# A change to a kernel

A Trainium2 kernel in raw Bass. Each change is traced through the code before it is run; then its result is given, and at the end why.

## The inputs

From the reference program:

~~~python
kernel_name = 'mk_adj_preln_d1_adj_256_28811c'
_drawn_inputs = setup_inputs
def setup_inputs(seed: int = 0):
    np.random.seed(seed)
    _w = jnp.asarray
    def _rec_inputs():
        import jax
        import jax.numpy as jnp
        _gk = jax.random.key(seed)
        x = -0.0005207 + 1.001 * jax.random.normal(jax.random.fold_in(_gk, 1), (8192, 256), jnp.float32)
        _w = (1.0 + jnp.arange(8192, dtype=jnp.float32)) ** -0.5
        _w = _w / _w.mean()
        _pij = jnp.clip(0.000488281 * _w[:, None] * _w[None, :], 0.0, 1.0)
        _a = jax.random.uniform(jax.random.fold_in(_gk, 2), (8192, 8192)) < _pij
        adj = _a.astype(jnp.int32)
        return x, adj
    x, adj = _rec_inputs()
    def _L0_gnn_setup():
        import jax, jax.numpy as jnp
        import numpy as np
        N, IN_DIM, OUT_DIM = (8192, 256, 256)
        NEG_INF = -1000000000.0
        key = jax.random.key(seed)
        k1, k2, k3, k4 = jax.random.split(key, 4)
        X = jax.random.normal(k1, (N, IN_DIM), dtype=jnp.float32)
        A = jax.random.randint(k2, (N, N), 0, 2).astype(jnp.int32)
        W_fc = jax.random.normal(k3, (IN_DIM, OUT_DIM), dtype=jnp.float32) * (1.0 / np.sqrt(IN_DIM))
        b_fc = jnp.zeros((OUT_DIM,), dtype=jnp.float32)
        w_att = jax.random.normal(k4, (2 * OUT_DIM,), dtype=jnp.float32) * (1.0 / np.sqrt(2 * OUT_DIM))
        b_att = jnp.zeros((), dtype=jnp.float32)
        return {'X': X, 'A': A, 'W_fc': W_fc, 'b_fc': b_fc, 'w_att': w_att, 'b_att': b_att}
    _L0_gnn_all = _L0_gnn_setup()
    _L0_gnn_in = {k: v for k, v in _L0_gnn_all.items() if k in ('W_fc', 'b_fc', 'w_att', 'b_att', )}
    del _L0_gnn_all
    return {
        "x": x,
        "adj": adj,
        "L0_gnn_W_fc": _L0_gnn_in["W_fc"],
        "L0_gnn_b_fc": _L0_gnn_in["b_fc"],
        "L0_gnn_w_att": _L0_gnn_in["w_att"],
        "L0_gnn_b_att": _L0_gnn_in["b_att"],
    }
def setup_inputs(seed=0):
    import zlib
    import numpy as np
    out = dict(_drawn_inputs(seed))
    spreads = {'L0_gnn_b_fc': (0.0, 0.1)}
    factors = {}
    for name, (base, spread) in spreads.items():
        noise = np.random.default_rng([zlib.crc32(name.encode()), seed]).standard_normal(out[name].shape)
        drawn = base * np.exp(spread * noise) if base else spread * noise
        out[name] = jnp.asarray(drawn.astype(out[name].dtype))
    for name, factor in factors.items():
        out[name] = (out[name] * factor).astype(out[name].dtype)
    return out
~~~

## The kernel

This version passes the check below. Parts that the changes do not touch are left out, as marked.

~~~python
from contextlib import ExitStack
import concourse.bass as bass
from concourse import mybir
ALU = mybir.AluOpType
ACT = mybir.ActivationFunctionType
AX = mybir.AxisListType
F32, F16, I32 = mybir.dt.float32, mybir.dt.float16, mybir.dt.int32
F8, BF16 = mybir.dt.float8e4, mybir.dt.bfloat16
P = 128
N = 8192
D = 256
NT = N // P
KH = D // P
LN_EPS = 1e-5
NV = D + 1
NE = D + 2
PITCH = 264
HIGH = PITCH
GT = 4
NG = NT // GT
DC = GT // 2
Q = 4
QP = P // Q
F = P // QP
CW = N // Q
PACK = 4
CWORDS = CW // PACK
PAIRS = NT // 2
QUARTER_ORDER = (0, 2, 1, 3)
RAW_TILES = 4
RAW = RAW_TILES * F
AHEAD = 6
RING = 4
UNROLL = 8
FIRST_ROWS = 3
PAIRS_G = GT // 2
STATS_AFTER = {0: (1,), 1: (2,), 2: (3,), 3: (4, 5), 4: (6,), 5: (7, 8), 6: (9,), 7: (10,), 9: (11,), 11: (12,), 12: (13,), 13: (14,), 14: (15,)}
EARLY_STEPS = [0] * 7 + [2, 3, 2, 3, 1, 1, 1, 1, 3]
LAST_PIECE = 12
PIECES = [(0, 2), (2, 4)] + [(t, t + 4) for t in range(4, NT - LAST_PIECE, 4)] + [(NT - LAST_PIECE, NT)]
SHIFT = 8
TOP = 32768.0
TINY = 1e-20
RSTD_STEPS = 5
EPI_STEPS = 7
NEG_INF = -1e9
MAX_SPREAD = 6.0
MAX_DEPTH = 1e8
MIN_G, MAX_G = 1e-12, 1e15
GEN_STEPS = 7
def build(nc, x, adj, w_fc, b_fc, w_att, b_att, scratch, out):
    with ExitStack() as ctx:
        def sb(name, shape, dt=F32):
            return ctx.enter_context(nc.sbuf_tensor(name, shape, dt))
        def sem(name):
            return ctx.enter_context(nc.semaphore(name))
# ... lines 57 to 61 left out
        mean_var = sb("mean_var", [P, NG, GT, 2])
        neg_mean = sb("neg_mean", [P, NG, GT - DC])
        std = sb("std", [P, NT])
        rstd = sb("rstd", [P, NT])
        var_eps = sb("var_eps", [P, GT])
        newton = sb("newton", [P, GT])
        y_t = sb("y_t", [P, 2, 2 * D])
        w_ext = sb("w_ext", [P, KH, NE])
        wa_b = sb("wa_b", [P, 2 * D])
        b_all = sb("b_all", [P, D])
        g_part = sb("g_part", [P, GT, D])
        ident = sb("ident", [P, P])
        ones_n = sb("ones_n", [P, P])
# ... lines 75 to 77 left out
        g_bound = sb("g_bound", [P, 1])
# ... lines 79 to 85 left out
        row_shift = sb("row_shift", [P, 1])
        checks = sb("checks", [P, 4])
        direct = sb("direct", [P, 1], I32)
# ... lines 89 to 96 left out
        late = sb("late", [P, 3 * GT, D])
        g_ext = g_mem[:, SHIFT:]
# ... lines 99 to 108 left out
        g_sum, g_mean = late[:, 10], late[:, 11]
# ... lines 110 to 116 left out
        gen_turned = y_t[:, :, 0:P]
        row_max, neg_row_max = den, lonely
        acc = ctx.enter_context(nc.psum_tensor("acc", [P, RING, 512], F32))
        turn_acc = ctx.enter_context(nc.psum_tensor("turn_acc", [P, 2, 512], F32))
        side_acc = ctx.enter_context(nc.psum_tensor("side_acc", [P, 2, 512], F32))
        g_acc = acc
        extremes_all = side_acc[:, 1, D:D + 3]
# ... lines 124 to 139 left out
        var_ready = sem("var_ready")
        std_ready = sem("std_ready")
        rstd_step = sem("rstd_step")
        neg_mean_ready = sem("neg_mean_ready")
        y_dve = sem("y_dve")
        y_act = sem("y_act")
        yt_psum = sem("yt_psum")
        yt_ready = sem("yt_ready")
        g_psum = sem("g_psum")
        g_ready = sem("g_ready")
        part_sum = sem("part_sum")
        g_sum_ready = sem("g_sum_ready")
        g_mean_psum = sem("g_mean_psum")
        g_mean_ready = sem("g_mean_ready")
# ... lines 154 to 156 left out
        extremes_all_ready = sem("extremes_all_ready")
        neg_m_ready = sem("neg_m_ready")
# ... lines 159 to 163 left out
        masked = sem("masked")
# ... lines 165 to 168 left out
        shift_step = sem("shift_step")
        check_step = sem("check_step")
# ... lines 171 to 190 left out
        def load_tile(i, slot):
            for q in QUARTER_ORDER:
                nc.gpsimd.dma_start(raw[q * QP:(q + 1) * QP, F * slot:F * (slot + 1)], adj_quarters[i, q]).then_inc(raw_in[slot], 16)
        def wait(eng, s, count):
            if not isinstance(count, int) or count > 0:
                eng.wait_ge(s, count)
# ... lines 197 to 247 left out
        def _(pool):
            nc.gpsimd.memset(ident[:], 0.0).then_inc(ident_ready, 1)
            pool.wait_ge(ident_ready, 1)
            nc.gpsimd.affine_select(out=ident[:], in_=ident[:], compare_op=ALU.not_equal, fill=1.0, base=0,
                                    pattern=[[-1, P]], channel_multiplier=1).then_inc(ident_ready, 1)
            pool.wait_ge(x_in[NG - 1], 16)
            for i in range(RAW_TILES):
                load_tile(i, i)
            pool.wait_ge(g_ready, GT)
            nc.gpsimd.tensor_copy(g_part[:], g_ext[:, 0:GT, 0:D]).then_inc(part_sum, 1)
            def add_group(g):
                pool.wait_ge(g_ready, GT * (g + 1))
                pool.wait_ge(part_sum, g)
                nc.gpsimd.tensor_tensor(g_part[:], g_part[:], g_ext[:, bass.ds(g * GT, GT), 0:D], ALU.add).then_inc(part_sum, 1)
            with pool.Fori(1, 7) as g:
                add_group(g)
            pool.wait_ge(masked, F)
            load_tile(RAW_TILES, 0)
            with pool.Fori(7, 12) as g:
                add_group(g)
            pool.wait_ge(masked, 2 * F)
            load_tile(RAW_TILES + 1, 1)
            with pool.Fori(12, NG) as g:
                add_group(g)
            pool.wait_ge(part_sum, NG)
            nc.gpsimd.tensor_tensor(g_part[:, 0:2], g_part[:, 0:2], g_part[:, 2:4], ALU.add).then_inc(part_sum, 1)
            pool.wait_ge(part_sum, NG + 1)
            nc.gpsimd.tensor_tensor(g_sum, g_part[:, 0], g_part[:, 1], ALU.add).then_inc(g_sum_ready, 1)
            def next_tile(i, slot):
                pool.wait_ge(masked, F * (i - RAW_TILES + 1))
                load_tile(i, slot)
            with pool.If(is_direct(pool) > 0):
# ... lines 280 to 285 left out
        def _(pe):
            pe.wait_ge(ident_ready, 2)
            def turn(w, m):
                q = 2 * PAIRS_G * w + m
                g, k = 2 * w + m // PAIRS_G, m // PAIRS_G % 2
                if m % PAIRS_G == 0:
                    pe.wait_ge(y_dve, DC * (g + 1))
                else:
                    pe.wait_ge(y_act, (GT - DC) * (g + 1))
                wait(pe, yt_ready, q - 1)
                for n in range(2):
                    for h in range(KH):
                        mm = nc.tensor.transpose(turn_acc[:, m % 2, n * D + h * P:n * D + (h + 1) * P],
                                                 y[:, k, m % PAIRS_G * 2 + n, h * P:(h + 1) * P], ident[:])
                mm.then_inc(yt_psum, 1)
            def times_w(w, m):
                q = 2 * PAIRS_G * w + m
                pe.wait_ge(yt_ready, q + 1)
                for n in range(2):
                    t = 2 * q + n
                    wait(pe, g_ready, t - GT + 1)
                    for h in range(KH):
                        mm = nc.tensor.matmul(g_acc[:, (2 * m + n) % GT, 0:NE], y_t[:, m % 2, n * D + h * P:n * D + (h + 1) * P], w_ext[:, h],
                                              start=(h == 0), stop=(h == KH - 1))
                    mm.then_inc(g_psum, 1)
            def two_groups(w, last=False):
                for m in range(2 * PAIRS_G):
                    if not (last and m == 2 * PAIRS_G - 1):
                        turn(w, m + 1)
                    times_w(w, m)
            turn(0, 0)
            pe.wait_ge(w_ready, 1)
            two_groups(0)
            pe.wait_ge(w_sq_ready, 1)
            pe.wait_ge(consts, 2)
            for k in range(KH):
                mm = nc.tensor.matmul(side_acc[:, 0, 0:D], ones_n[:], w_sq[:, k], start=(k == 0), stop=(k == KH - 1))
            mm.then_inc(norms_psum, 1)
            with pe.Fori(1, NG // 2 - 1) as w:
                two_groups(w)
            two_groups(NG // 2 - 1, last=True)
            pe.wait_ge(extremes_ready, 3)
            nc.tensor.transpose(side_acc[0:3, 0, 0:P], extremes[:], ident[:]).then_inc(extremes_turned, 1)
            pe.wait_ge(max_step, 2)
            nc.tensor.matmul(extremes_all, ones_n[0:3, :], max_diag[:], start=True, stop=True).then_inc(extremes_all_ready, 1)
            def products(bank, slot, t):
                turned_t = at[:, slot, t // PACK, :, t % PACK]
                def low_product():
                    return nc.tensor.matmul(acc[:, bank, 0:D], turned_t, low[:, t], start=False, stop=False)
                def high_product():
                    return nc.tensor.matmul(acc[:, bank, 0:D + 2], turned_t, high_e[:, t], start=(t == 0), stop=(t == NT - 1))
                if t == 0:
                    high_product()
                    return low_product()
                low_product()
                return high_product()
            def direct_products():
                pe.wait_ge(es_ready, 3)
                for first, end in PIECES:
                    pe.wait_ge(lo_dve, end)
                    for row in range(FIRST_ROWS):
                        if first == 0:
                            pe.wait_ge(transposed, F * (row + 1))
                        for t in range(first, end):
                            mm = products(row, row, t)
                        if end == NT:
                            mm.then_inc(summed, 1)
                    if end == NT - LAST_PIECE:
                        pe.wait_ge(g_sum_ready, 1)
                        nc.tensor.matmul(side_acc[:, 1, 0:D], ones_n[:], g_sum, start=True, stop=True).then_inc(g_mean_psum, 1)
                def row_tile(i, bank, slot):
                    pe.wait_ge(transposed, F * (i + 1))
                    wait(pe, out_ready, i - RING + 1)
                    pe.nop(nofuse=True)
                    for t in range(NT):
                        mm = products(bank, slot, t)
                    mm.then_inc(summed, 1)
# ... lines 363 to 389 left out
        def _(act):
# ... lines 391 to 394 left out
            act.wait_ge(consts, 2)
            def deviation(g):
                act.wait_ge(var_ready, GT * (g + 1))
                nc.scalar.activation(std[:, bass.ds(GT * g, GT)], mean_var[:, bass.ds(g, 1), :, 1], ACT.Sqrt, bias=eps[:, 0:1]).then_inc(std_ready, 1)
            def centre(g, k, n):
                act.wait_ge(neg_mean_ready, g + 1)
                wait(act, yt_psum, PAIRS_G * (g - 1))
                nc.scalar.activation(y[:, k, n], g_ext[:, bass.ds(GT * g + n, 1), 0:D], ACT.Relu,
                                     bias=neg_mean[:, bass.ds(g, 1), n - DC:n - DC + 1]).then_inc(y_act, 1)
            def turned_y(q, slot):
                act.wait_ge(yt_psum, q + 1)
                wait(act, g_psum, 2 * (q - 1))
                nc.scalar.activation(y_t[:, slot], turn_acc[:, slot], ACT.Copy).then_inc(yt_ready, 1)
            def scaled_g(g, n):
                act.wait_ge(g_psum, GT * g + n + 1)
                act.wait_ge(rstd_step, RSTD_STEPS * (g + 1))
                nc.scalar.activation(g_ext[:, GT * g + n, 0:NE], g_acc[:, n, 0:NE], ACT.Copy, scale=rstd[:, bass.ds(GT * g + n, 1)]).then_inc(g_ready, 1)
            def group(w, k, last=False):
                g = 2 * w + k
                turned_y(PAIRS_G * g, 0)
                if not last:
                    deviation(g + 1)
                scaled_g(g - 1, 2)
                scaled_g(g - 1, 3)
                if not last:
                    centre(g + 1, 1 - k, 2)
                turned_y(PAIRS_G * g + 1, 1)
                scaled_g(g, 0)
                scaled_g(g, 1)
                if not last:
                    centre(g + 1, 1 - k, 3)
            deviation(0)
            centre(0, 0, 2)
            centre(0, 0, 3)
            turned_y(0, 0)
            turned_y(1, 1)
            deviation(1)
            centre(1, 1, 2)
            centre(1, 1, 3)
            scaled_g(0, 0)
            scaled_g(0, 1)
            group(0, 1)
            with act.Fori(1, 3) as w:
                for k in range(2):
                    group(w, k)
            for k in range(2):
                group(3, k)
            act.wait_ge(norm_max, 1)
            nc.scalar.activation(w_norm[:], w_norm_sq[:], ACT.Sqrt, scale=float(D * N)).then_inc(norm_root, 1)
            with act.Fori(4, NG // 2 - 1) as w:
                for k in range(2):
                    group(w, k)
            group(NG // 2 - 1, 0)
            group(NG // 2 - 1, 1, last=True)
            for n in range(2, GT):
                scaled_g(NG - 1, n)
            act.preload_act_table(ACT.Exp)
            act.wait_ge(neg_m_ready, 1)
            nc.scalar.activation(e[:], g_ext[:, :, D], ACT.Exp, bias=neg_m[:, 0:1]).then_inc(e_ready, 1)
            def high_part(w, n):
                t = UNROLL * w + n
                wait(act, lo_dve, t - SHIFT + 1)
                nc.scalar.activation(high[:, t], g_ext[:, t, 0:D], ACT.Copy, scale=es[:, bass.ds(t, 1)]).then_inc(hi_ready, 1)
# ... lines 458 to 460 left out
            def direct_parts():
                with act.Fori(1, NT // UNROLL) as w:
                    act.wait_ge(part_sum, 2 * w)
                    for n in range(UNROLL):
                        high_part(w, n)
                act.wait_ge(g_mean_psum, 1)
                nc.scalar.activation(g_mean, side_acc[:, 1, 0:D], ACT.Copy).then_inc(g_mean_ready, 1)
            def general_exponentials():
                def row_tile(w):
# ... lines 470 to 483 left out
        def _(dve):
            nc.vector.memset(ones_n[:], 1.0 / N).then_inc(consts, 1)
            nc.vector.memset(eps[:], LN_EPS).then_inc(consts, 1)
            def statistics(g, n):
                nc.vector.bn_stats(stats[:, n], g_ext[:, GT * g + n, 0:D]).then_inc(stats_done, 1)
            def aggregate(g, n):
                nc.vector.bn_aggr(mean_var[:, g, n], stats[:, n]).then_inc(var_ready, 1)
            def newton_step(g, step):
                group_rstd = rstd[:, GT * g:GT * (g + 1)]
                if step == 0:
                    dve.wait_ge(std_ready, g + 1)
                    nc.vector.reciprocal(group_rstd, std[:, GT * g:GT * (g + 1)]).then_inc(rstd_step, 1)
                if step == 1:
                    dve.wait_ge(rstd_step, RSTD_STEPS * g + 1)
                    nc.vector.tensor_tensor(newton[:], group_rstd, group_rstd, ALU.mult).then_inc(rstd_step, 1)
                    nc.vector.tensor_scalar(var_eps[:], mean_var[:, g, :, 1], LN_EPS, None, ALU.add).then_inc(rstd_step, 1)
                if step == 2:
                    dve.wait_ge(rstd_step, RSTD_STEPS * g + 3)
                    nc.vector.scalar_tensor_tensor(newton[:], newton[:], -0.5, var_eps[:], ALU.mult, ALU.mult).then_inc(rstd_step, 1)
                if step == 3:
                    dve.wait_ge(rstd_step, RSTD_STEPS * g + 4)
                    nc.vector.scalar_tensor_tensor(group_rstd, newton[:], 1.5, group_rstd, ALU.add, ALU.mult).then_inc(rstd_step, 1)
            def group_statistics(g, newton_of=None):
                if g == 0:
                    dve.wait_ge(x_first_in, 16)
                else:
                    dve.wait_ge(x_in[g], 16)
                for n in range(GT + 1):
                    if g == 0 and n == DC:
                        dve.wait_ge(x_in[0], 16)
                    if n < GT:
                        statistics(g, n)
                        if newton_of is not None:
                            newton_step(newton_of, n)
                    if n > 0:
                        dve.wait_ge(stats_done, GT * g + n)
                        aggregate(g, n - 1)
                dve.wait_ge(var_ready, GT * (g + 1))
                nc.vector.tensor_scalar(neg_mean[:, g], mean_var[:, g, DC:GT, 0], -1.0, None, ALU.mult).then_inc(neg_mean_ready, 1)
            def centre(g):
                dve.wait_ge(var_ready, GT * (g + 1))
                wait(dve, yt_psum, PAIRS_G * (g - 1))
                for n in range(DC):
                    nc.vector.tensor_scalar(y[:, g % 2, n], g_ext[:, GT * g + n, 0:D], mean_var[:, g, n, 0:1], 0.0,
                                            ALU.subtract, ALU.max).then_inc(y_dve, 1)
            def weights():
                dve.wait_ge(weights_in, 32)
                for j, half in ((0, 1), (1, 0)):
                    for k in range(KH):
                        last = nc.vector.tensor_tensor_reduce(out=w_prod[:, j, k], in0=w_ext[:, k, 0:D],
                                                              in1=wa_b[:, half * D:(half + 1) * D],
                                                              scale=1.0, scalar=0.0, op0=ALU.mult, op1=ALU.add,
                                                              accum_out=w_ext[:, k, D + j:D + j + 1])
                last.then_inc(w_ready, 1)
            def squares():
                nc.vector.tensor_tensor(w_sq, w_ext[:, :, 0:D], w_ext[:, :, 0:D], ALU.mult).then_inc(w_sq_ready, 1)
            def shift():
                dve.wait_ge(w_ready, 1)
                dve.wait_ge(biases_in, 32)
                for j in range(2):
                    nc.vector.tensor_tensor_reduce(out=w_prod[:, j, 0], in0=b_all[:], in1=wa_b[:, j * D:(j + 1) * D],
                                                   scale=1.0, scalar=0.0, op0=ALU.mult, op1=ALU.add,
                                                   accum_out=shift_terms[:, 1 + j:2 + j]).then_inc(shift_step, 1)
                dve.wait_ge(shift_step, 2)
                nc.vector.tensor_reduce(row_shift[:], shift_terms[:], AX.X, ALU.add).then_inc(shift_step, 1)
            def largest_norm():
                dve.wait_ge(norms_psum, 1)
                nc.vector.tensor_reduce(w_norm_sq[:], side_acc[:, 0, 0:D], AX.X, ALU.max).then_inc(norm_max, 1)
            def bound():
                dve.wait_ge(norm_root, 1)
                nc.vector.tensor_scalar(g_bound[:], w_norm[:], TINY, None, ALU.max).then_inc(bound_step, 1)
                dve.wait_ge(bound_step, 1)
                nc.vector.reciprocal(inv_bound[:], g_bound[:]).then_inc(bound_step, 1)
                dve.wait_ge(bound_step, 2)
                nc.vector.tensor_scalar(e_scale[:], inv_bound[:], TOP, None, ALU.mult).then_inc(bound_step, 1)
            def make_mask(i, f, slot, use):
                dve.wait_ge(raw_in[slot], 16 * Q * use)
                wait(dve, transposed, F * (i - 1) + f + 1)
                dve.nop(nofuse=True)
                nc.vector.tensor_scalar(mask[:, f], raw[:, F * slot + f], 0.0, None, ALU.is_gt, saturate=False).then_inc(masked, 1)
            def transpose_mask(i, slot, f):
                dve.wait_ge(masked, F * i + f + 1)
                wait(dve, summed, i - RING + 1)
                nc.vector.transpose(turned[:, slot, :, f], words[:, f]).then_inc(transposed, 1)
            def first_masks(j):
                i, f = j // (2 * F), j % F
                if j // F % 2 == 0:
                    make_mask(i, f, i, 1)
                else:
                    transpose_mask(i, i, f)
            group_statistics(0)
            centre(0)
            weights()
            group_statistics(1, newton_of=0)
            centre(1)
            squares()
            shift()
            group_statistics(2, newton_of=1)
            done = 0
            for g in range(2, NG):
                centre(g)
                ahead = STATS_AFTER.get(g, ())
                for k, later in enumerate(ahead):
                    group_statistics(later, newton_of=g if k == 0 else None)
# ... lines 588 to 591 left out
                for j in range(EARLY_STEPS[g]):
                    if not ahead:
                        newton_step(g, j)
                    first_masks(done + j)
                if not ahead:
                    for step in range(EARLY_STEPS[g], GT):
                        newton_step(g, step)
                done += EARLY_STEPS[g]
            dve.wait_ge(g_ready, NT)
            nc.vector.tensor_reduce(extremes[:, 0:1], g_ext[:, :, D], AX.X, ALU.max).then_inc(extremes_ready, 1)
            nc.vector.tensor_reduce(least[:], g_ext[:, :, D:NE].rearrange("p t c -> p c t"), AX.X, ALU.min).then_inc(extremes_ready, 1)
            dve.wait_ge(extremes_ready, 2)
            nc.vector.tensor_scalar(extremes[:, 1:3], least[:], -1.0, None, ALU.mult).then_inc(extremes_ready, 1)
# ... lines 605 to 609 left out
            dve.wait_ge(extremes_all_ready, 1)
            nc.vector.tensor_scalar(neg_m[:], extremes_all[:, 0:1], -1.0, None, ALU.mult).then_inc(neg_m_ready, 1)
            spread, depth = checks[:, 0:1], checks[:, 1:2]
            nc.vector.tensor_scalar(spread, extremes_all[:, 0:1], extremes_all[:, 1:2], MAX_SPREAD, ALU.add, ALU.is_le).then_inc(check_step, 1)
            dve.wait_ge(bound_step, 3)
            dve.wait_ge(e_ready, 1)
            nc.vector.tensor_scalar(es[:], e[:], e_scale[:, 0:1], None, ALU.mult).then_inc(es_ready, 1)
            nc.vector.tensor_scalar(e_high, e[:], TOP, None, ALU.mult).then_inc(es_ready, 1)
            dve.wait_ge(es_ready, 2)
            nc.vector.scalar_tensor_tensor(e_low, e[:], TOP, e_high, ALU.mult, ALU.subtract).then_inc(es_ready, 1)
            dve.wait_ge(shift_step, 3)
            nc.vector.scalar_tensor_tensor(depth, extremes_all[:, 1:2], extremes_all[:, 2:3], row_shift[:],
                                           ALU.add, ALU.subtract).then_inc(check_step, 1)
            dve.wait_ge(check_step, 2)
            nc.vector.tensor_scalar(depth, depth, MAX_DEPTH, None, ALU.is_le).then_inc(check_step, 1)
            nc.vector.tensor_scalar(checks[:, 2:3], g_bound[:], MIN_G, None, ALU.is_ge).then_inc(check_step, 1)
            nc.vector.tensor_scalar(checks[:, 3:4], g_bound[:], MAX_G, None, ALU.is_le).then_inc(check_step, 1)
            dve.wait_ge(check_step, 5)
            nc.vector.tensor_reduce(direct[:], checks[:], AX.X, ALU.min).then_inc(check_step, 1)
            def low_part(t):
                dve.wait_ge(hi_ready, t + 1)
                nc.vector.scalar_tensor_tensor(low[:, t], g_ext[:, t, 0:D], es[:, bass.ds(t, 1)], high[:, t],
                                               ALU.mult, ALU.subtract).then_inc(lo_dve, 1)
            def epilogue(w, n):
# ... lines 634 to 641 left out
                dve.wait_ge(epi_step, EPI_STEPS * i + 4)
                nc.vector.tensor_scalar(den[:], den[:], inv_bound[:, 0:1], None, ALU.mult).then_inc(epi_step, 1)
                dve.wait_ge(epi_step, EPI_STEPS * i + 5)
                nc.vector.reciprocal(rden[:], den[:]).then_inc(epi_step, 1)
                nc.vector.scalar_tensor_tensor(base, g_mean, lonely[:, 0:1], shifted, ALU.mult, ALU.add).then_inc(epi_step, 1)
                dve.wait_ge(epi_step, EPI_STEPS * i + 7)
                wait(dve, stored[n], 16 * w)
                nc.vector.scalar_tensor_tensor(y_out[:, n], acc[:, n, 0:D], rden[:, 0:1], base,
                                               ALU.mult, ALU.add).then_inc(out_ready, 1)
            def ring(w):
                for n in range(RING):
                    i = RING * w + n
                    for f in range(F):
                        make_mask(i, f, n, w + 1)
                    epilogue(w - 1, n)
                    for f in range(F):
                        transpose_mask(i, n, f)
# ... lines 659 to 664 left out
            def direct_rows():
# ... lines 666 to 671 left out
                dve.wait_ge(g_mean_ready, 1)
# ... lines 673 to 714 left out
_INS = ["x", "adj", "L0_gnn_W_fc", "L0_gnn_b_fc", "L0_gnn_w_att", "L0_gnn_b_att"]
def kernel(**inputs):
# ... lines 717 to 721 left out
    for name in _INS:
# ... lines 723 to 726 left out
        args.append(nc.dram_tensor(name, a.shape, mybir.dt.from_np(a.dtype), kind="ExternalInput").ap())
    args.append(nc.dram_tensor("scratch", (N,), F32, kind="Internal").ap())
    args.append(nc.dram_tensor("out", (N, D), F32, kind="ExternalOutput").ap())
# ... lines 730 to 733 left out
~~~

## The check

Each version is built for the chip and then run in the instruction-level simulator with its race detector on. The run must end, and the outputs must be finite and agree with the reference within bounds. A version can fail by a data race, a semaphore race, a deadlock, NaN or inf, wrong values, a read of memory that it has not written, or a refusal by the build. The simulator fills memory that was never written with NaN and refuses most reads of bytes that still belong to an earlier tile.

## Change 1, to the kernel above

~~~diff
--- before.py
+++ after.py
@@ -33,9 +33,9 @@
 RING = 4
 UNROLL = 8
 FIRST_ROWS = 3
-PAIRS_G = GT // 2
-STATS_AFTER = {0: (1,), 1: (2,), 2: (3,), 3: (4, 5), 4: (6,), 5: (7, 8), 6: (9,), 7: (10,), 9: (11,), 11: (12,), 12: (13,), 13: (14,), 14: (15,)}
-EARLY_STEPS = [0] * 7 + [2, 3, 2, 3, 1, 1, 1, 1, 3]
+JOIN = 16
+STATS_BEFORE = {1: (2,), 2: (3,), 3: (4,), 4: (5,), 5: (6, 7), 6: (8,), 7: (9, 10), 8: (11, 12), 10: (13,), 11: (14,), 12: (15,)}
+EARLY_STEPS = [0] * 9 + [3, 2, 2, 2, 4, 4, 4]
 LAST_PIECE = 12
 PIECES = [(0, 2), (2, 4)] + [(t, t + 4) for t in range(4, NT - LAST_PIECE, 4)] + [(NT - LAST_PIECE, NT)]
 SHIFT = 8
@@ -61,15 +61,16 @@
         stats = sb("stats", [P, GT, 6])
         mean_var = sb("mean_var", [P, NG, GT, 2])
         neg_mean = sb("neg_mean", [P, NG, GT - DC])
+        y_sums = sb("y_sums", [P, KH, NG])
+        y_sum = sb("y_sum", [P, KH])
         std = sb("std", [P, NT])
         rstd = sb("rstd", [P, NT])
-        var_eps = sb("var_eps", [P, GT])
-        newton = sb("newton", [P, GT])
-        y_t = sb("y_t", [P, 2, 2 * D])
+        newton = sb("newton", [P, 2, GT])
+        y_t = sb("y_t", [P, 2, KH, GT * P])
         w_ext = sb("w_ext", [P, KH, NE])
         wa_b = sb("wa_b", [P, 2 * D])
         b_all = sb("b_all", [P, D])
-        g_part = sb("g_part", [P, GT, D])
+        mean_rows = sb("mean_rows", [P, KH, P])
         ident = sb("ident", [P, P])
         ones_n = sb("ones_n", [P, P])
         eps = sb("eps", [P, 1])
@@ -94,7 +95,7 @@
         rden = sb("rden", [P, 1])
         lonely = sb("lonely", [P, 1])
         e_sums = sb("e_sums", [P, 2])
-        late = sb("late", [P, 3 * GT, D])
+        late = sb("late", [P, 3 * GT - 1, D])
         g_ext = g_mem[:, SHIFT:]
         slots = g_mem[:].rearrange("p t c -> p (t c)").bitcast(F16).rearrange("p (t c) -> p t c", c=2 * PITCH)
         low, high = slots[:, :, 0:D], slots[:, :, HIGH:HIGH + D]
@@ -106,7 +107,7 @@
         x_res, y_out = late[:, 0:RING], late[:, RING:2 * RING]
         shifted = late[:, 8]
         base = late[:, 9]
-        g_sum, g_mean = late[:, 10], late[:, 11]
+        g_mean = late[:, 10]
         w_work = turned[:, RING - 1].rearrange("p t f b -> p (t f b)").bitcast(F32).rearrange("p (j k d) -> p j k d", j=4, k=KH)
         w_prod, w_sq = w_work[:, 0:2], w_work[:, 2]
         gen_adj = raw[:, 0:2 * F].rearrange("p f c -> p (f c)").bitcast(I32)
@@ -114,7 +115,7 @@
         gen_scores = raw[:, 2 * F:RAW].rearrange("p f c -> p (f c)").bitcast(F32)
         gen_blocks = gen_scores.rearrange("p (a t) -> p t a", t=NT)
         gen_s_dst = turned[:].rearrange("p h t f b -> p (h t f b)").bitcast(F32)
-        gen_turned = y_t[:, :, 0:P]
+        gen_turned = y_t[:, :, 0, 0:P]
         row_max, neg_row_max = den, lonely
         acc = ctx.enter_context(nc.psum_tensor("acc", [P, RING, 512], F32))
         turn_acc = ctx.enter_context(nc.psum_tensor("turn_acc", [P, 2, 512], F32))
@@ -140,15 +141,14 @@
         var_ready = sem("var_ready")
         std_ready = sem("std_ready")
         rstd_step = sem("rstd_step")
-        neg_mean_ready = sem("neg_mean_ready")
         y_dve = sem("y_dve")
         y_act = sem("y_act")
         yt_psum = sem("yt_psum")
         yt_ready = sem("yt_ready")
         g_psum = sem("g_psum")
         g_ready = sem("g_ready")
-        part_sum = sem("part_sum")
-        g_sum_ready = sem("g_sum_ready")
+        y_sum_step = sem("y_sum_step")
+        mean_rows_ready = sem("mean_rows_ready")
         g_mean_psum = sem("g_mean_psum")
         g_mean_ready = sem("g_mean_ready")
         extremes_ready = sem("extremes_ready")
@@ -253,26 +253,9 @@
             pool.wait_ge(x_in[NG - 1], 16)
             for i in range(RAW_TILES):
                 load_tile(i, i)
-            pool.wait_ge(g_ready, GT)
-            nc.gpsimd.tensor_copy(g_part[:], g_ext[:, 0:GT, 0:D]).then_inc(part_sum, 1)
-            def add_group(g):
-                pool.wait_ge(g_ready, GT * (g + 1))
-                pool.wait_ge(part_sum, g)
-                nc.gpsimd.tensor_tensor(g_part[:], g_part[:], g_ext[:, bass.ds(g * GT, GT), 0:D], ALU.add).then_inc(part_sum, 1)
-            with pool.Fori(1, 7) as g:
-                add_group(g)
-            pool.wait_ge(masked, F)
-            load_tile(RAW_TILES, 0)
-            with pool.Fori(7, 12) as g:
-                add_group(g)
-            pool.wait_ge(masked, 2 * F)
-            load_tile(RAW_TILES + 1, 1)
-            with pool.Fori(12, NG) as g:
-                add_group(g)
-            pool.wait_ge(part_sum, NG)
-            nc.gpsimd.tensor_tensor(g_part[:, 0:2], g_part[:, 0:2], g_part[:, 2:4], ALU.add).then_inc(part_sum, 1)
-            pool.wait_ge(part_sum, NG + 1)
-            nc.gpsimd.tensor_tensor(g_sum, g_part[:, 0], g_part[:, 1], ALU.add).then_inc(g_sum_ready, 1)
+            for i in range(RAW_TILES, AHEAD):
+                pool.wait_ge(masked, F * (i - RAW_TILES + 1))
+                load_tile(i, i % RAW_TILES)
             def next_tile(i, slot):
                 pool.wait_ge(masked, F * (i - RAW_TILES + 1))
                 load_tile(i, slot)
@@ -285,49 +268,47 @@
         @block.tensor
         def _(pe):
             pe.wait_ge(ident_ready, 2)
-            def turn(w, m):
-                q = 2 * PAIRS_G * w + m
-                g, k = 2 * w + m // PAIRS_G, m // PAIRS_G % 2
-                if m % PAIRS_G == 0:
-                    pe.wait_ge(y_dve, DC * (g + 1))
-                else:
-                    pe.wait_ge(y_act, (GT - DC) * (g + 1))
-                wait(pe, yt_ready, q - 1)
-                for n in range(2):
+            def turn(g, k):
+                pe.wait_ge(y_dve, DC * (g + 1))
+                pe.wait_ge(y_act, (GT - DC) * (g + 1))
+                wait(pe, yt_ready, KH * g)
+                for h in range(KH):
+                    for n in range(GT):
+                        mm = nc.tensor.transpose(turn_acc[:, h, n * P:(n + 1) * P], y[:, k, n, h * P:(h + 1) * P], ident[:])
+                    mm.then_inc(yt_psum, 1)
+            def times_w(g, k):
+                pe.wait_ge(yt_ready, KH * (g + 1))
+                for n in range(GT):
+                    wait(pe, g_ready, GT * (g - 1) + n + 1 + (n + 1) % 2)
                     for h in range(KH):
-                        mm = nc.tensor.transpose(turn_acc[:, m % 2, n * D + h * P:n * D + (h + 1) * P],
-                                                 y[:, k, m % PAIRS_G * 2 + n, h * P:(h + 1) * P], ident[:])
-                mm.then_inc(yt_psum, 1)
-            def times_w(w, m):
-                q = 2 * PAIRS_G * w + m
-                pe.wait_ge(yt_ready, q + 1)
-                for n in range(2):
-                    t = 2 * q + n
-                    wait(pe, g_ready, t - GT + 1)
-                    for h in range(KH):
-                        mm = nc.tensor.matmul(g_acc[:, (2 * m + n) % GT, 0:NE], y_t[:, m % 2, n * D + h * P:n * D + (h + 1) * P], w_ext[:, h],
+                        mm = nc.tensor.matmul(g_acc[:, n, 0:NE], y_t[:, k, h, n * P:(n + 1) * P], w_ext[:, h],
                                               start=(h == 0), stop=(h == KH - 1))
                     mm.then_inc(g_psum, 1)
-            def two_groups(w, last=False):
-                for m in range(2 * PAIRS_G):
-                    if not (last and m == 2 * PAIRS_G - 1):
-                        turn(w, m + 1)
-                    times_w(w, m)
             turn(0, 0)
             pe.wait_ge(w_ready, 1)
-            two_groups(0)
+            for g in range(2):
+                turn(g + 1, (g + 1) % 2)
+                times_w(g, g)
             pe.wait_ge(w_sq_ready, 1)
             pe.wait_ge(consts, 2)
             for k in range(KH):
                 mm = nc.tensor.matmul(side_acc[:, 0, 0:D], ones_n[:], w_sq[:, k], start=(k == 0), stop=(k == KH - 1))
             mm.then_inc(norms_psum, 1)
             with pe.Fori(1, NG // 2 - 1) as w:
-                two_groups(w)
-            two_groups(NG // 2 - 1, last=True)
+                for k in range(2):
+                    turn(2 * w + k + 1, 1 - k)
+                    times_w(2 * w + k, k)
+            turn(NG - 1, 1)
+            times_w(NG - 2, 0)
+            times_w(NG - 1, 1)
             pe.wait_ge(extremes_ready, 3)
             nc.tensor.transpose(side_acc[0:3, 0, 0:P], extremes[:], ident[:]).then_inc(extremes_turned, 1)
             pe.wait_ge(max_step, 2)
             nc.tensor.matmul(extremes_all, ones_n[0:3, :], max_diag[:], start=True, stop=True).then_inc(extremes_all_ready, 1)
+            pe.wait_ge(mean_rows_ready, KH)
+            for h in range(KH):
+                mm = nc.tensor.matmul(side_acc[:, 1, 0:D], mean_rows[:, h], w_ext[:, h, 0:D], start=(h == 0), stop=(h == KH - 1))
+            mm.then_inc(g_mean_psum, 1)
             def products(bank, slot, t):
                 turned_t = at[:, slot, t // PACK, :, t % PACK]
                 def low_product():
@@ -343,16 +324,17 @@
                 pe.wait_ge(es_ready, 3)
                 for first, end in PIECES:
                     pe.wait_ge(lo_dve, end)
-                    for row in range(FIRST_ROWS):
+                    for row in range(FIRST_ROWS if end >= JOIN else FIRST_ROWS - 1):
                         if first == 0:
                             pe.wait_ge(transposed, F * (row + 1))
-                        for t in range(first, end):
+                        begin = first
+                        if end == JOIN and row == FIRST_ROWS - 1:
+                            pe.wait_ge(transposed, F * FIRST_ROWS)
+                            begin = 0
+                        for t in range(begin, end):
                             mm = products(row, row, t)
                         if end == NT:
                             mm.then_inc(summed, 1)
-                    if end == NT - LAST_PIECE:
-                        pe.wait_ge(g_sum_ready, 1)
-                        nc.tensor.matmul(side_acc[:, 1, 0:D], ones_n[:], g_sum, start=True, stop=True).then_inc(g_mean_psum, 1)
                 def row_tile(i, bank, slot):
                     pe.wait_ge(transposed, F * (i + 1))
                     wait(pe, out_ready, i - RING + 1)
@@ -397,57 +379,56 @@
                 act.wait_ge(var_ready, GT * (g + 1))
                 nc.scalar.activation(std[:, bass.ds(GT * g, GT)], mean_var[:, bass.ds(g, 1), :, 1], ACT.Sqrt, bias=eps[:, 0:1]).then_inc(std_ready, 1)
             def centre(g, k, n):
-                act.wait_ge(neg_mean_ready, g + 1)
-                wait(act, yt_psum, PAIRS_G * (g - 1))
+                act.wait_ge(rstd_step, RSTD_STEPS * (g + 1))
+                wait(act, yt_psum, KH * (g - 1))
                 nc.scalar.activation(y[:, k, n], g_ext[:, bass.ds(GT * g + n, 1), 0:D], ACT.Relu,
-                                     bias=neg_mean[:, bass.ds(g, 1), n - DC:n - DC + 1]).then_inc(y_act, 1)
-            def turned_y(q, slot):
-                act.wait_ge(yt_psum, q + 1)
-                wait(act, g_psum, 2 * (q - 1))
-                nc.scalar.activation(y_t[:, slot], turn_acc[:, slot], ACT.Copy).then_inc(yt_ready, 1)
-            def scaled_g(g, n):
-                act.wait_ge(g_psum, GT * g + n + 1)
-                act.wait_ge(rstd_step, RSTD_STEPS * (g + 1))
-                nc.scalar.activation(g_ext[:, GT * g + n, 0:NE], g_acc[:, n, 0:NE], ACT.Copy, scale=rstd[:, bass.ds(GT * g + n, 1)]).then_inc(g_ready, 1)
-            def group(w, k, last=False):
-                g = 2 * w + k
-                turned_y(PAIRS_G * g, 0)
-                if not last:
-                    deviation(g + 1)
-                scaled_g(g - 1, 2)
-                scaled_g(g - 1, 3)
-                if not last:
-                    centre(g + 1, 1 - k, 2)
-                turned_y(PAIRS_G * g + 1, 1)
-                scaled_g(g, 0)
-                scaled_g(g, 1)
-                if not last:
-                    centre(g + 1, 1 - k, 3)
+                                     bias=neg_mean[:, bass.ds(g, 1), n - DC:n - DC + 1], scale=rstd[:, bass.ds(GT * g + n, 1)]).then_inc(y_act, 1)
+            def turned_y(g, k):
+                for h in range(KH):
+                    act.wait_ge(yt_psum, KH * g + h + 1)
+                    wait(act, g_psum, GT * (g - 1))
+                    nc.scalar.activation(y_t[:, k, h], turn_acc[:, h], ACT.Relu, accum_out=y_sums[:, h, bass.ds(g, 1)]).then_inc(yt_ready, 1)
+            def stored_g(g, m):
+                act.wait_ge(g_psum, GT * g + 2 * m + 2)
+                nc.scalar.activation(g_ext[:, bass.ds(GT * g + 2 * m, 2), 0:NE], g_acc[:, 2 * m:2 * m + 2, 0:NE], ACT.Copy).then_inc(g_ready, 2)
             deviation(0)
-            centre(0, 0, 2)
-            centre(0, 0, 3)
+            for n in range(DC, GT):
+                centre(0, 0, n)
+            deviation(1)
             turned_y(0, 0)
+            for n in range(DC, GT):
+                centre(1, 1, n)
             turned_y(1, 1)
-            deviation(1)
-            centre(1, 1, 2)
-            centre(1, 1, 3)
-            scaled_g(0, 0)
-            scaled_g(0, 1)
-            group(0, 1)
+            stored_g(0, 0)
+            deviation(2)
+            stored_g(0, 1)
+            for n in range(DC, GT):
+                centre(2, 0, n)
+            deviation(3)
+            def group(g, k, centred=True, deviated=True):
+                turned_y(g + 1, 1 - k)
+                if deviated:
+                    deviation(g + 3)
+                if centred:
+                    centre(g + 2, k, 2)
+                stored_g(g, 0)
+                if centred:
+                    centre(g + 2, k, 3)
+                stored_g(g, 1)
+            group(1, 1)
             with act.Fori(1, 3) as w:
                 for k in range(2):
-                    group(w, k)
-            for k in range(2):
-                group(3, k)
+                    group(2 * w + k, k)
             act.wait_ge(norm_max, 1)
             nc.scalar.activation(w_norm[:], w_norm_sq[:], ACT.Sqrt, scale=float(D * N)).then_inc(norm_root, 1)
-            with act.Fori(4, NG // 2 - 1) as w:
+            with act.Fori(3, NG // 2 - 2) as w:
                 for k in range(2):
-                    group(w, k)
-            group(NG // 2 - 1, 0)
-            group(NG // 2 - 1, 1, last=True)
-            for n in range(2, GT):
-                scaled_g(NG - 1, n)
+                    group(2 * w + k, k)
+            group(NG - 4, 0)
+            group(NG - 3, 1, deviated=False)
+            group(NG - 2, 0, centred=False, deviated=False)
+            stored_g(NG - 1, 0)
+            stored_g(NG - 1, 1)
             act.preload_act_table(ACT.Exp)
             act.wait_ge(neg_m_ready, 1)
             nc.scalar.activation(e[:], g_ext[:, :, D], ACT.Exp, bias=neg_m[:, 0:1]).then_inc(e_ready, 1)
@@ -460,7 +441,6 @@
                 high_part(0, n)
             def direct_parts():
                 with act.Fori(1, NT // UNROLL) as w:
-                    act.wait_ge(part_sum, 2 * w)
                     for n in range(UNROLL):
                         high_part(w, n)
                 act.wait_ge(g_mean_psum, 1)
@@ -489,20 +469,23 @@
             def aggregate(g, n):
                 nc.vector.bn_aggr(mean_var[:, g, n], stats[:, n]).then_inc(var_ready, 1)
             def newton_step(g, step):
-                group_rstd = rstd[:, GT * g:GT * (g + 1)]
+                group_rstd, half, mean, var = rstd[:, GT * g:GT * (g + 1)], newton[:, g % 2], mean_var[:, g, :, 0], mean_var[:, g, :, 1]
                 if step == 0:
                     dve.wait_ge(std_ready, g + 1)
                     nc.vector.reciprocal(group_rstd, std[:, GT * g:GT * (g + 1)]).then_inc(rstd_step, 1)
                 if step == 1:
                     dve.wait_ge(rstd_step, RSTD_STEPS * g + 1)
-                    nc.vector.tensor_tensor(newton[:], group_rstd, group_rstd, ALU.mult).then_inc(rstd_step, 1)
-                    nc.vector.tensor_scalar(var_eps[:], mean_var[:, g, :, 1], LN_EPS, None, ALU.add).then_inc(rstd_step, 1)
+                    nc.vector.scalar_tensor_tensor(half, var, LN_EPS, group_rstd, ALU.add, ALU.mult).then_inc(rstd_step, 1)
                 if step == 2:
+                    dve.wait_ge(rstd_step, RSTD_STEPS * g + 2)
+                    nc.vector.scalar_tensor_tensor(half, half, -0.5, group_rstd, ALU.mult, ALU.mult).then_inc(rstd_step, 1)
+                if step == 3:
                     dve.wait_ge(rstd_step, RSTD_STEPS * g + 3)
-                    nc.vector.scalar_tensor_tensor(newton[:], newton[:], -0.5, var_eps[:], ALU.mult, ALU.mult).then_inc(rstd_step, 1)
-                if step == 3:
+                    nc.vector.scalar_tensor_tensor(group_rstd, half, 1.5, group_rstd, ALU.add, ALU.mult).then_inc(rstd_step, 1)
+                if step == 4:
                     dve.wait_ge(rstd_step, RSTD_STEPS * g + 4)
-                    nc.vector.scalar_tensor_tensor(group_rstd, newton[:], 1.5, group_rstd, ALU.add, ALU.mult).then_inc(rstd_step, 1)
+                    nc.vector.scalar_tensor_tensor(neg_mean[:, g], mean[:, DC:GT], -1.0, rstd[:, GT * g + DC:GT * (g + 1)],
+                                                   ALU.mult, ALU.mult).then_inc(rstd_step, 1)
             def group_statistics(g, newton_of=None):
                 if g == 0:
                     dve.wait_ge(x_first_in, 16)
@@ -513,19 +496,18 @@
                         dve.wait_ge(x_in[0], 16)
                     if n < GT:
                         statistics(g, n)
-                        if newton_of is not None:
-                            newton_step(newton_of, n)
+                    if newton_of is not None:
+                        newton_step(newton_of, n)
                     if n > 0:
                         dve.wait_ge(stats_done, GT * g + n)
                         aggregate(g, n - 1)
-                dve.wait_ge(var_ready, GT * (g + 1))
-                nc.vector.tensor_scalar(neg_mean[:, g], mean_var[:, g, DC:GT, 0], -1.0, None, ALU.mult).then_inc(neg_mean_ready, 1)
             def centre(g):
-                dve.wait_ge(var_ready, GT * (g + 1))
-                wait(dve, yt_psum, PAIRS_G * (g - 1))
+                dve.wait_ge(rstd_step, RSTD_STEPS * g + 4)
+                wait(dve, yt_psum, KH * (g - 1))
                 for n in range(DC):
-                    nc.vector.tensor_scalar(y[:, g % 2, n], g_ext[:, GT * g + n, 0:D], mean_var[:, g, n, 0:1], 0.0,
-                                            ALU.subtract, ALU.max).then_inc(y_dve, 1)
+                    t = GT * g + n
+                    nc.vector.tensor_scalar(y[:, g % 2, n], g_ext[:, t, 0:D], mean_var[:, g, n, 0:1], rstd[:, t:t + 1],
+                                            ALU.subtract, ALU.mult).then_inc(y_dve, 1)
             def weights():
                 dve.wait_ge(weights_in, 32)
                 for j, half in ((0, 1), (1, 0)):
@@ -556,6 +538,14 @@
                 nc.vector.reciprocal(inv_bound[:], g_bound[:]).then_inc(bound_step, 1)
                 dve.wait_ge(bound_step, 2)
                 nc.vector.tensor_scalar(e_scale[:], inv_bound[:], TOP, None, ALU.mult).then_inc(bound_step, 1)
+                nc.vector.tensor_scalar(checks[:, 2:3], g_bound[:], MIN_G, None, ALU.is_ge).then_inc(check_step, 1)
+                nc.vector.tensor_scalar(checks[:, 3:4], g_bound[:], MAX_G, None, ALU.is_le).then_inc(check_step, 1)
+            def mean_row():
+                dve.wait_ge(yt_ready, KH * NG)
+                nc.vector.tensor_reduce(y_sum[:], y_sums[:], AX.X, ALU.add).then_inc(y_sum_step, 1)
+                dve.wait_ge(y_sum_step, 1)
+                for h in range(KH):
+                    nc.vector.tensor_scalar(mean_rows[:, h], ones_n[:], y_sum[:, h:h + 1], None, ALU.mult).then_inc(mean_rows_ready, 1)
             def make_mask(i, f, slot, use):
                 dve.wait_ge(raw_in[slot], 16 * Q * use)
                 wait(dve, transposed, F * (i - 1) + f + 1)
@@ -572,31 +562,35 @@
                 else:
                     transpose_mask(i, i, f)
             group_statistics(0)
+            weights()
+            for step in range(RSTD_STEPS):
+                newton_step(0, step)
             centre(0)
-            weights()
-            group_statistics(1, newton_of=0)
-            centre(1)
-            squares()
-            shift()
-            group_statistics(2, newton_of=1)
+            group_statistics(1)
             done = 0
-            for g in range(2, NG):
+            for g in range(1, NG):
+                before = STATS_BEFORE.get(g, ())
+                for k, later in enumerate(before):
+                    group_statistics(later, newton_of=g if k == 0 else None)
+                if not before:
+                    for step in range(RSTD_STEPS):
+                        newton_step(g, step)
+                        if step < EARLY_STEPS[g]:
+                            first_masks(done + step)
                 centre(g)
-                ahead = STATS_AFTER.get(g, ())
-                for k, later in enumerate(ahead):
-                    group_statistics(later, newton_of=g if k == 0 else None)
+                if g == 2:
+                    squares()
+                if g == 3:
+                    shift()
                 if g == 4:
                     largest_norm()
                 if g == 8:
                     bound()
-                for j in range(EARLY_STEPS[g]):
-                    if not ahead:
-                        newton_step(g, j)
-                    first_masks(done + j)
-                if not ahead:
-                    for step in range(EARLY_STEPS[g], GT):
-                        newton_step(g, step)
+                if before:
+                    for step in range(EARLY_STEPS[g]):
+                        first_masks(done + step)
                 done += EARLY_STEPS[g]
+            mean_row()
             dve.wait_ge(g_ready, NT)
             nc.vector.tensor_reduce(extremes[:, 0:1], g_ext[:, :, D], AX.X, ALU.max).then_inc(extremes_ready, 1)
             nc.vector.tensor_reduce(least[:], g_ext[:, :, D:NE].rearrange("p t c -> p c t"), AX.X, ALU.min).then_inc(extremes_ready, 1)
@@ -611,21 +605,19 @@
             nc.vector.tensor_scalar(neg_m[:], extremes_all[:, 0:1], -1.0, None, ALU.mult).then_inc(neg_m_ready, 1)
             spread, depth = checks[:, 0:1], checks[:, 1:2]
             nc.vector.tensor_scalar(spread, extremes_all[:, 0:1], extremes_all[:, 1:2], MAX_SPREAD, ALU.add, ALU.is_le).then_inc(check_step, 1)
+            dve.wait_ge(shift_step, 3)
+            nc.vector.scalar_tensor_tensor(depth, extremes_all[:, 1:2], extremes_all[:, 2:3], row_shift[:],
+                                           ALU.add, ALU.subtract).then_inc(check_step, 1)
+            dve.wait_ge(check_step, 4)
+            nc.vector.tensor_scalar(depth, depth, MAX_DEPTH, None, ALU.is_le).then_inc(check_step, 1)
+            dve.wait_ge(check_step, 5)
+            nc.vector.tensor_reduce(direct[:], checks[:], AX.X, ALU.min).then_inc(check_step, 1)
             dve.wait_ge(bound_step, 3)
             dve.wait_ge(e_ready, 1)
             nc.vector.tensor_scalar(es[:], e[:], e_scale[:, 0:1], None, ALU.mult).then_inc(es_ready, 1)
             nc.vector.tensor_scalar(e_high, e[:], TOP, None, ALU.mult).then_inc(es_ready, 1)
             dve.wait_ge(es_ready, 2)
             nc.vector.scalar_tensor_tensor(e_low, e[:], TOP, e_high, ALU.mult, ALU.subtract).then_inc(es_ready, 1)
-            dve.wait_ge(shift_step, 3)
-            nc.vector.scalar_tensor_tensor(depth, extremes_all[:, 1:2], extremes_all[:, 2:3], row_shift[:],
-                                           ALU.add, ALU.subtract).then_inc(check_step, 1)
-            dve.wait_ge(check_step, 2)
-            nc.vector.tensor_scalar(depth, depth, MAX_DEPTH, None, ALU.is_le).then_inc(check_step, 1)
-            nc.vector.tensor_scalar(checks[:, 2:3], g_bound[:], MIN_G, None, ALU.is_ge).then_inc(check_step, 1)
-            nc.vector.tensor_scalar(checks[:, 3:4], g_bound[:], MAX_G, None, ALU.is_le).then_inc(check_step, 1)
-            dve.wait_ge(check_step, 5)
-            nc.vector.tensor_reduce(direct[:], checks[:], AX.X, ALU.min).then_inc(check_step, 1)
             def low_part(t):
                 dve.wait_ge(hi_ready, t + 1)
                 nc.vector.scalar_tensor_tensor(low[:, t], g_ext[:, t, 0:D], es[:, bass.ds(t, 1)], high[:, t],
@@ -643,6 +635,7 @@
                 nc.vector.tensor_scalar(den[:], den[:], inv_bound[:, 0:1], None, ALU.mult).then_inc(epi_step, 1)
                 dve.wait_ge(epi_step, EPI_STEPS * i + 5)
                 nc.vector.reciprocal(rden[:], den[:]).then_inc(epi_step, 1)
+                dve.wait_ge(g_mean_ready, 1)
                 nc.vector.scalar_tensor_tensor(base, g_mean, lonely[:, 0:1], shifted, ALU.mult, ALU.add).then_inc(epi_step, 1)
                 dve.wait_ge(epi_step, EPI_STEPS * i + 7)
                 wait(dve, stored[n], 16 * w)
@@ -669,7 +662,6 @@
                     make_mask(3, f, 3, 1)
                 for f in range(F):
                     transpose_mask(3, 3, f)
-                dve.wait_ge(g_mean_ready, 1)
                 ring(1)
                 with dve.Fori(2, NT // RING) as w:
                     ring(w)
~~~

### Trace

1. The diff in order.
   - Constants: `PAIRS_G` goes. `JOIN`, `STATS_BEFORE` and a new `EARLY_STEPS` arrive.
   - Buffers: `y_sums`, `y_sum` and `mean_rows` are new. `newton` gets two slots, `y_t` becomes `[P, 2, KH, 512]`, `late` has 11 rows, and `g_part`, `var_eps` and `g_sum` go.
   - Semaphores: `neg_mean_ready`, `part_sum` and `g_sum_ready` go. `y_sum_step` and `mean_rows_ready` come.
   - Pool: the group sums go and the loads become a plain loop.
   - PE: `turn` and `times_w` work per group. The mean matmul into `side_acc[:, 1, 0:D]` moves to just after `extremes_all`. Row 2 joins at piece end 16.
   - ACT: `centre` gains a scale, `turned_y` gains Relu and `accum_out`, and `stored_g` copies two banks.
   - DVE: Newton has five steps, `centre` subtracts and multiplies, the last `var_ready` wait of the statistics goes, `mean_row` is added, the checks move, and `g_mean_ready` is waited for in the epilogue.

2. Arithmetic. ACT computes relu(rstd·x − mean·rstd) and DVE computes (x − mean)·rstd without a Relu. `turned_y` applies Relu to both halves, which changes nothing on ACT's half. The old rstd scale of g is now inside y. `half` becomes (var+eps)·r, then −0.5·that·r, then (half+1.5)·r, the same Newton step as before. `mean_rows[:, h]` is y_sum/N in every column, so its product with `w_ext[:, h, 0:D]` over two h gives the mean of g on every partition. The values agree.

3. Newton counts. Steps 0 to 4 add one each, so `RSTD_STEPS` = 5 matches. Step 4 waits 5g+4, DVE `centre` waits 5g+4 (rstd final), and ACT `centre` waits 5(g+1) (`neg_mean` written). `group_statistics` runs n = 0..4, and `newton_step` now stands outside `if n < GT`, so step 4 is reached.

4. PSUM in the group loop. Does `times_w` overwrite a bank before its copy? `GT * (g - 1) + n + 1 + (n + 1) % 2` for g=1 gives 2, 2, 4, 4, and `stored_g(0, m)` raises `g_ready` to 2 and then 4. For g=0 the values are ≤ 0 and `wait` skips them. For g=15 they are 58, 58, 60, 60. `turn(g)` waits `yt_ready` 2g, so both turn banks have been copied. `turned_y(g)` waits `g_psum` 4(g−1), which frees slot g%2. `stored_g` reads banks 2m and 2m+1 after both sums; the Trainium skill, "Advanced Engine Details and Errata", says one instruction may read several PSUM banks. These waits hold.

5. Could the pipeline deadlock? ACT's `group(g)` does `turned_y(g+1)`, `deviation(g+3)`, `centre(g+2)`, `stored_g(g)`.
   - First trips: DVE newton(1) needs `deviation(1)`, which comes after ACT `centre(0)` with `rstd_step` 5, already reached. Newton(2) needs `deviation(2)`, after `stored_g(0, 0)`, which needs `turn(1)` and `centre(1)`, both earlier on DVE.
   - Middle: newton(8) needs `deviation(8)` in group 5, behind `turned_y(6)`, which needs DVE `centre(6)`, done. Statistics of 8 were done at g=6.
   - Side work: `largest_norm` at g=4 needs squares from g=2. `bound` at g=8 needs `norm_root`, issued after group 5, which asks nothing past statistics 8.
   - Last: loops cover groups 1, 2–5, 6–11, then 12, 13, 14 and `stored_g(15)`. `deviation(15)` is in group 12 and `centre(15)` in group 13.
   No cycle appears.

6. `stats` has four slots, and the wait on `var_ready` after a group is removed. Can `statistics(7, 0)` overwrite a slot still being read when 6 and 7 run back to back? The last wait of group 6 is `stats_done` for `statistics(6, 3)`, issued after aggregates 0 and 1. Before `statistics(7, 2)` the wait for `statistics(7, 0)` comes, which was issued after aggregates 2 and 3. Every slot has a completion between reader and new writer, provided DVE's strict FIFO also completes in that order. Small remaining doubt.

7. Early masks. The steps sum to 21, so j reaches 20: i=2, f=0, a transpose into slot 2. `w_work` lies in slot 3, so its bytes are untouched. `JOIN` is a piece end (12, 16), and row 2 begins at t=0 there, so its first product still carries `start=True`. The order inside `low_parts` is left out.

8. Checks. `bound` gives `check_step` 2, spread 3, depth 4, depth limit 5, direct 6. The waits 4 and 5 cover their operands. Removing `part_sum` from the high parts is sound, since nothing on Pool reads `g_ext` now. `g_mean = late[:, 10]` is inside the 11 rows.

9. The moved mean matmul. PE now runs:
   `nc.tensor.matmul(extremes_all, ...).then_inc(extremes_all_ready, 1)`
   `pe.wait_ge(mean_rows_ready, KH)`
   `mm = nc.tensor.matmul(side_acc[:, 1, 0:D], mean_rows[:, h], ...)`.
   `extremes_all` is `side_acc[:, 1, D:D + 3]`. One row of `side_acc` is 512 fp32 = 2048 bytes, so both are in bank 1, columns 256–258 and 0–255, on all 128 partitions.
   Its readers are on DVE, after `dve.wait_ge(extremes_all_ready, 1)`: `neg_m`, spread and depth.
   Does any wait hold PE until those reads end? `mean_row()` is called before `dve.wait_ge(g_ready, NT)`, so `mean_rows_ready` reaches 2 before the extremes are even reduced. When PE arrives, the wait is already met.

10. Was that order present before? The old matmul stood in `direct_products`, after `es_ready` 3 and `lo_dve` 52. DVE issues `low_part` after all its `extremes_all` reads, so those waits ordered the write behind them. Both waits vanished with the move, and `mean_rows_ready` replaces neither.

11. Do disjoint columns rescue it? The Trainium skill, "PSUM — Partial Sum Buffer", states that a TensorE write and a VectorE read of one bank × quadrant at once collide even at disjoint columns, and that readers mostly get wrong data. The `start=(h == 0)` clear touches only bits, so `extremes_all` keeps its data; the trouble is the simultaneous access. The same semaphore that lets DVE read leaves PE free to start two 256-column fp32 matmuls, so overlap is the normal schedule here.

12. Other users of bank 1: ACT's `g_mean` read waits `g_mean_psum` and comes after high parts whose `es` DVE produces after its last read of `extremes_all`. That pair is ordered. Bank 0's norms were read at g=4, long before the extremes are transposed.

13. Weighing. The values, group-loop counts and queue orders hold. The `stats` reuse closes on FIFO completion. The unordered pair in `side_acc` bank 1, PE's mean matmul against DVE's `neg_m`, spread and depth reads, has no closing line and arises on every run. The forecast is a PSUM bank conflict reported as a data race. What could spare it is a detector that compares only bytes.

Verdict before the run: it fails with a data race (chance of passing: 17 in 100).

### Result

The version failed with a data race.

~~~text
PsumBankConflict: PSUM bank conflict (core 0): DVE READ(side_acc) and the earlier PE WRITE(side_acc) both use PSUM bank 7, partitions 0-31, and nothing orders them: the earlier instruction is PE instruction #262 and engine DVE is only synchronized with PE instructions through #260.
Prior Instruction I-581 :  PE Matmult out=[dt.float32@side_acc_set+512:[[1024, 128], [1, 256]]] in=[dt.float32@w_ext_set+258:[[516, 128], [1, 256]], dt.float32@mean_rows_set+128:[[256, 128], [1, 128]]] start_tensor_calc=False stop_tensor_calc=True tile_size=(128, 128) tile_position=(0, 0)  update:S[g_mean_psum]++1
Current Instruction I-4232 : DVE TensorScalarPtr wait:S[extremes_all_ready]>=1 out=[dt.float32@neg_m_set:[[1, 128], [1, 1]]] in=[dt.float32@side_acc_set+768:[[1024, 128], [1, 1]], -1] op0=AluOpType.mult reverse0=False op1=AluOpType.bypass reverse1=False apply_transpose=False is_tensor_scalar_addr=False is_scalar_tensor_tensor=False is_tensor_tensor_scan=False negate_second_output=False  update:S[neg_m_ready]++1
~~~

## Trying a fix

Step 9 found this: PE #262 (I-581, `update:S[g_mean_psum]`) is the second mean matmul, DVE's I-4232 is the `neg_m` read, and `extremes_all_ready` covers PE only through #260. A repair can order them; issuing the mean before `extremes_all` lets that semaphore cover both.

~~~diff
--- before.py
+++ after.py
@@ -302,12 +302,12 @@
             times_w(NG - 2, 0)
             times_w(NG - 1, 1)
+            pe.wait_ge(mean_rows_ready, KH)
+            for h in range(KH):
+                mm = nc.tensor.matmul(side_acc[:, 1, 0:D], mean_rows[:, h], w_ext[:, h, 0:D], start=(h == 0), stop=(h == KH - 1))
+            mm.then_inc(g_mean_psum, 1)
             pe.wait_ge(extremes_ready, 3)
             nc.tensor.transpose(side_acc[0:3, 0, 0:P], extremes[:], ident[:]).then_inc(extremes_turned, 1)
             pe.wait_ge(max_step, 2)
             nc.tensor.matmul(extremes_all, ones_n[0:3, :], max_diag[:], start=True, stop=True).then_inc(extremes_all_ready, 1)
-            pe.wait_ge(mean_rows_ready, KH)
-            for h in range(KH):
-                mm = nc.tensor.matmul(side_acc[:, 1, 0:D], mean_rows[:, h], w_ext[:, h, 0:D], start=(h == 0), stop=(h == KH - 1))
-            mm.then_inc(g_mean_psum, 1)
             def products(bank, slot, t):
                 turned_t = at[:, slot, t // PACK, :, t % PACK]
~~~

`extremes_all_ready` now follows both mean matmuls in PE order. `mean_row()` precedes DVE's extremes and needs only `yt_ready`, so no cycle forms. The later `start=True` clears bits, leaving the mean's data. ACT reads the mean after `neg_m_ready`, behind that write, and after high parts whose `lo_dve` waits follow DVE's `extremes_all` reads. No count or size changes. What remains is a hidden fault in the left-out lines or the general branch; passing is likely. Chance of passing: 87 in 100.

The patched version passed the check.

The pass confirms that the new order closes the conflict and shows no second fault; the patched version was not run on a chip. It cures the fault. The extremes transpose now stands behind the mean matmuls in PE's queue. The wait for `mean_rows_ready` adds no new dependency to it, since DVE raises that semaphore before `extremes_ready` 3. Another place would be `direct_products`, behind its `es_ready` 3, which in the changed kernel follows the `extremes_all` reads.

## Why change 1 failed

The deciding rule is in the Trainium skill, "PSUM — Partial Sum Buffer": two engines may not use one bank × quadrant at once, even at disjoint columns. Before the change `lo_dve` 52 protected these lines. `es_ready` 3 did not cover the depth read, which DVE then issued after the third increment. A chip would be harmed whenever the accesses overlap, with `PSUM_COLLISION` and mostly wrong reads; not run.

The trace in hindsight. The forecast before the run was right. Steps 9 to 11 decided it, and they hold. The message settles step 13's doubt about a detector that "compares only bytes": the simulator reports a bank conflict between disjoint columns. The patched version's pass settles, for the simulator, step 6's doubt about `stats` reuse and step 5's search for a cycle, since it keeps those lines apart from PE's tail. Step 5 has one slip: it puts `turn(1)` on DVE, but `turn(1)` runs on PE, behind the DVE and ACT `centre(1)`; its finding of no cycle stands. Step 7 left the order inside `low_parts` open, and step 12 lists only printed users of the bank.

To carry over. When a matmul moves to an earlier place, list the waits it leaves behind and check everything in the PSUM bank and quadrants it writes, disjoint columns included, for a read or write by another engine that those waits used to order.
